# A change to a kernel

A Trainium2 kernel in raw Bass. Each change is traced through the code before it is run; then its result is given, and at the end why.

## The inputs

From the reference program:

~~~python
kernel_name = 'mk_seq_postln_d1_jaxref_r4_6ea376'
~~~

The reference program's inputs, by name, type and shape:

~~~text
L0_attn_x: float32 [1, 4096, 256]
L0_attn_Wqkv_w: float32 [256, 256]
L0_attn_Wqkv_b: float32 [256]
L0_attn_U: float32 [16, 32]
L0_attn_Wo_w: float32 [256, 256]
L0_ffn_w1_w: float32 [1024, 256]
L0_ffn_w1_s: float32 [1024]
L0_ffn_w2_w: float32 [1024, 256]
L0_ffn_w2_s: float32 [1024]
L0_ffn_h1_w: float32 [1024, 1024]
L0_ffn_h1_s: float32 [1024]
L0_ffn_h2_w: float32 [1024, 1024]
L0_ffn_h2_s: float32 [1024]
L0_ffn_w3_w: float32 [256, 1024]
L0_ffn_w3_s: float32 [256]
~~~

## The kernel

This version passes the check below. Parts that the changes do not touch are left out, as marked.

~~~python
import itertools
from contextlib import ExitStack
import numpy as np
import concourse.bass as bass
from concourse import mybir
F32, F32R, BF16, I32 = mybir.dt.float32, mybir.dt.float32r, mybir.dt.bfloat16, mybir.dt.int32
ALU = mybir.AluOpType
ACT = mybir.ActivationFunctionType
AX = mybir.AxisListType
P = 128
N, D, H = 4096, 256, 16
DK = D // H
HALF = DK // 2
NT = N // P
QW = 512
NQ = N // QW
TQ = QW // P
HT = NT // H
KT = N // P
DC = D // P
# ... lines 21 to 25 left out
KQ = 8
KEYS = KQ * P
QPB = KT // KQ
PAIRS = 2 * KT
NB_ALL = NQ * NBLK
SLOTS = 3
RING = 6
ROUND = 1.5 * 2.0 ** 23
EPS = 1e-5
YS = 2
XB, FB = 3, 4
WCHUNKS = (2 * DC * HID + 2 * HC * HID + HC * D) // QW
# ... lines 38 to 63 stand in the diff
           25: ((22, 1), (24, 0), (30, 3))}
LATE_BLOCKS = range(8, NB_ALL - 1)
LATE = [KT * _b + _u for _b in LATE_BLOCKS for _u in LATE_AT]
LATE_NUMBER = {_u: _k for _k, _u in enumerate(LATE)}
PLACES = {}
for _b in LATE_BLOCKS:
    for _u, _at in LATE_AT.items():
        for _what, (_v, _place) in zip((0, 1, "sums"), _at):
            PLACES.setdefault((KT * _b + _v, _place), []).append((_what, KT * _b + _u))
ACT_PAIRS = [(_u, _s) for _u in range(NB_ALL * KT) for _s in range(1 if _u in LATE_NUMBER else 2)]
# ... lines 74 to 86 left out
class Steps:
    def __init__(self, eng, sem, base=0):
        self.eng, self.sem, self.base, self.n = eng, sem, base, 0
    def did(self, ins):
        ins.then_inc(self.sem, 1)
        self.n += 1
    def settle(self):
        self.eng.wait_ge(self.sem, self.base + self.n)
def postln_block(nc, a, out):
    ctx = ExitStack()
    with ctx:
        def sb(name, shape, dt):
            return ctx.enter_context(nc.sbuf_tensor(name, shape, dt))
        def sem(name):
            return ctx.enter_context(nc.semaphore(name))
        KSD = nc.dram_tensor("KSD", (H, 2 * DK + 1, N), F32).ap()
        QSD = nc.dram_tensor("QSD", (H, 2 * DK + 2, N), F32).ap()
        ident = sb("ident", [P, P], F32)
        identb = sb("identb", [P, P], BF16)
        sgn = sb("sgn", [P, 2, DC, D], BF16)
        alpha = sb("alpha", [P, 2, D], F32)
# ... lines 108 to 112 left out
        sm = sb("sm", [P, 8, H], F32)
# ... lines 114 to 116 left out
        yq = sb("yq", [P, TQ, D], F32)
        same = sb("same", [P, QW], F32)
        flag = sb("flag", [1, 2], I32)
        epsc = sb("epsc", [P, 1], F32)
# ... lines 121 to 140 left out
        with ExitStack() as life:
# ... lines 142 to 145 left out
            PB, KSL, QSL, V17, accS, Y, LS, rl, first_y, first_x = scope(
                ("PB", [P, RING, 2 * QW], F32),
                ("KSL", [P, 2, 2, KEYS], F32R),
                ("QSL", [P, 2, 2, QW], F32R),
                ("V17", [P, NT, H, DK + 1], F32),
                ("accS", [P, QW], F32),
                ("Y", [P, YS, H, DK], F32),
                ("LS", [P, NB_ALL, H], F32),
                ("rl", [P, H], F32),
                ("first_y", [P, TQ * D], F32),
                ("first_x", [P, TQ, D], F32))
            mlp[True] = mlp_memory(True, weights)
            first_x1T = mlp[True][9]
            first_qb = first_y[:, 0:TQ * D // 2].bitcast(BF16).rearrange("p (i d) -> p i d", d=D)
# ... lines 160 to 166 stand in the diff
            ("rq", [P, TQ, H, DK], F32), ("rk", [P, TQ, H, DK], F32), ("rkT", [P, 2, QW], F32),
            ("sqq", [P, 2, QW], F32R), ("sqk", [P, 2, QW], F32R),
# ... lines 169 to 188 stand in the diff
        setup_full, setup_read = sem("setup_full"), sem("setup_read")
        q_high, k_high, q_abs, k_abs = sem("q_high"), sem("k_high"), sem("q_abs"), sem("k_abs")
        consts_ready, dve_s = sem("consts_ready"), sem("dve_s")
        q_first, consts_first = sem("q_first"), [sem(f"consts_first{k}") for k in range(2)]
        k_first = [sem(f"k_first{k}") for k in range(2)]
        q_out, k_out = [sem(f"q_out{g}") for g in range(NQ)], [sem(f"k_out{g}") for g in range(NQ)]
# ... lines 195 to 210 left out
        def wait_alone(eng, *waits):
            waits = [(sem, value if isinstance(value, int) else eng.to_reg(value)) for sem, value in waits]
            eng.wait_ge(consts_in, 16)
            for sem, value in waits:
                eng.wait_ge(sem, value)
        first, again = attempt("first", 3 * DK + 1), attempt("again", 3 * DK + 2)
# ... lines 217 to 288 left out
        def attend_act(act, at, n0, blocks, one):
            for pair in range(2 * blocks * KT):
                act.wait_ge(at["scores_ready"], n0 * PAIRS + (pair + 1 + one))
                if pair >= RING or one:
                    act.wait_ge(at["probs_free"], n0 * KT + (max(0, (pair - RING) // 2 + 1) + one))
# ... lines 294 to 296 left out
        def attend_dve(v, at, n0, blocks, one):
            sums = accS[:, :].rearrange("p (b f) -> p b f", f=VW)
            for b in range(blocks):
                s = Steps(v, at["dve_step"], n0 * 2 + (2 * b + 2 * one))
                v.wait_ge(at["probs_free"], n0 * KT + (b * KT + KT + one))
                if b > 0 or one:
                    v.wait_ge(at["y_ready"], n0 + (b + one))
                v.transpose(accS[:, :], ACC).then_inc(at["acc_saved"], 1)
# ... lines 305 to 310 left out
                v.tensor_tensor(Y[:, b % YS, :, :], sums[:, :, 0:DK], rl[:, :].unsqueeze(2).to_broadcast([P, H, DK]),
                                ALU.mult).then_inc(at["y_ready"], 1)
        y_rows = a["y"].rearrange("(n r) (q c) -> n (r q) c", n=NB_ALL, c=H * DK)
        def load_keys(sp, at, q, hb, rows=(0, 1)):
            k = q % QPB
            ks = KSD.rearrange("(s e) r k -> e r s k", e=2)
            for e in rows:
                for r0, r1, to in ((0, 2 * DK, 0), (DK, 2 * DK, 2 * DK)):
                    sp.dma_start(KSL[64 * e + to:64 * e + to + r1 - r0, q % 2, :, :].bitcast(F32),
                                 ks[e, r0:r1, 2 * hb:2 * hb + 2, k * KEYS:(k + 1) * KEYS]).then_inc(at["k_in"][q % 2], 16)
        def load_consts(sp, q, hb, came):
            ks = KSD.rearrange("(s e) r k -> e r s k", e=2)
            for e in range(2):
                sp.dma_start(KSL[64 * e + 3 * DK:64 * e + 3 * DK + 1, q % 2, :, :].bitcast(F32),
                             ks[e, 2 * DK:2 * DK + 1, 2 * hb:2 * hb + 2, 0:KEYS]).then_inc(came, 16)
        def load_queries(sp, at, b, hb, j, came=None):
            qs = QSD.rearrange("(s e) r k -> e r s k", e=2)
            for e in range(2):
                for r0, r1, to in ((0, DK, 0), (0, at["rows"] - DK, DK)):
                    sp.dma_start(QSL[64 * e + to:64 * e + to + r1 - r0, b % 2, :, :].bitcast(F32),
                                 qs[e, r0:r1, 2 * hb:2 * hb + 2, bass.ds(j * QW, QW)]).then_inc(came or at["q_in"][b % 2], 16)
        def attend_sp(sp, at, n0, j0, blocks, one):
# ... lines 333 to 344 left out
            for q in range(blocks * QPB):
                if q >= 2:
                    sp_wait(at["scores_ready"], n0 * PAIRS + ((q - 1) * 2 * KQ + one))
                load_keys(sp, at, q, q // QPB % NBLK)
                b = q // QPB
                if q % QPB == 1:
                    if b > 0:
                        spill(b - 1)
                    if b + 1 < blocks:
                        load_queries(sp, at, b + 1, (b + 1) % NBLK, j0 + (b + 1) // NBLK)
# ... lines 355 to 367 stand in the diff
                for k in range(TQ):
                    for c in range(DC):
                        ins = pe.transpose(turned[:, k * DC + c, :], qb[:, k, c * P:(c + 1) * P], identb[:, :])
            elif what == PR:
                pe.wait_ge(qT_saved, g + 1)
                for k in range(2):
                    for c in range(DC):
                        ins = pe.matmul(bank[:, k * D:(k + 1) * D], qTb[:, (2 * i + k) * DC + c, :], sgn[:, 0, c, :],
                                        start=c == 0, stop=c == DC - 1)
            elif what in (KT_, QT_):
                src, ready = (rk, rk_ready) if what == KT_ else (rq, rq_ready)
                pe.wait_ge(ready, 2 * g + 2)
                for k in range(TQ):
                    ins = pe.transpose(bank[:, k * P:(k + 1) * P], src[:, k, 8 * i:8 * i + 8, :].rearrange("p a f -> p (a f)"),
# ... lines 382 to 388 stand in the diff
                for half in range(2):
                    ins = pe.matmul(bank[0:H, :], nbk[:, half, :], src[:, half, :], start=half == 0, stop=half == 1)
            elif what == KM:
# ... lines 392 to 397 stand in the diff
                    eng.wait_ge(k_first[k], 64)
# ... lines 399 to 405 stand in the diff
            use = USE[what, i, g]
            bank = PS[:, bank_number[use], :]
            if what in (XT, KT_, KG, QT_):
                act.wait_ge(setup_full, use + 1)
                if what == XT:
                    if g:
                        act.wait_ge(setup_full, USE[PR, 1, g - 1] + 1)
                    act.copy(qTb[:, :, :].rearrange("p a b -> p (a b)"), bank.bitcast(BF16)).then_inc(qT_saved, 1)
                elif what == KT_:
                    if g:
# ... lines 416 to 430 stand in the diff
                    act.wait_ge(setup_full, USE[QN, 0, g - 1] + 1)
                act.activation(sqq[:, :, :], qhl[:, 0, :, :].bitcast(F32), ACT.Abs).then_inc(q_abs, 1)
        def quantise(v, s, g):
            m = mx[:, g % 2, :, :]
            src = xg[:, g % 2, :, :]
            v.wait_ge(x_in[g % 2], 16 * (g // 2) + 16)
            s.did(v.tensor_reduce(m[:, 0, :], src, AX.X, ALU.max, apply_absolute_value=True))
            s.settle()
            maxima(v, s, m)
            for i in range(TQ):
                ins = v.tensor_scalar(xq[:, i, :], src[:, i, :], m[:, 1, i:i + 1], 7.0, ALU.mult, ALU.mult)
            ins.then_inc(x_used, 1)
            v.wait_ge(x_used, g + 1)
            if g:
                v.wait_ge(setup_full, USE[XT, 0, g - 1] + 1)
            v.tensor_scalar(qb[:, :, :], xq[:, :, :], ROUND, -ROUND, ALU.add, ALU.add).then_inc(q_ready, 1)
            v.wait_ge(q_ready, g + 1)
        def rotate_queries(v, s, g):
# ... lines 449 to 457 left out
            if g:
                v.wait_ge(setup_full, USE[QT_, 1, g - 1] + 1)
            v.tensor_tensor(rq[:, :, :, 0:HALF], t[0], t[1], ALU.subtract).then_inc(rq_ready, 1)
            v.tensor_tensor(rq[:, :, :, HALF:DK], t[2], t[3], ALU.add).then_inc(rq_ready, 1)
        def keys_of(x):
            return x.rearrange("p i c f -> p (i c) f").rearrange("p (h k) f -> p h k f", h=TQ // HT)
        def rotate_keys(v, s, g):
# ... lines 465 to 472 left out
            for k, (x, y) in enumerate(((even, cos), (odd, sin), (even, sin), (odd, cos))):
                s.did(v.tensor_tensor(t[k], x, y, ALU.mult))
            s.settle()
            if g:
                v.wait_ge(setup_full, USE[KT_, 1, g - 1] + 1)
            v.tensor_tensor(rkv[:, :, :, 0:HALF], t[0], t[1], ALU.subtract).then_inc(rk_ready, 1)
            v.tensor_tensor(rkv[:, :, :, HALF:DK], t[2], t[3], ALU.add).then_inc(rk_ready, 1)
        def setup_dve(v, s, what, i, g):
            use = USE[what, i, g]
            bank = PS[:, bank_number[use], :]
            before = use < len(BEFORE)
# ... lines 484 to 489 stand in the diff
                    if g:
# ... lines 491 to 496 stand in the diff
                v.wait_ge(setup_full, use + 1)
                for k in range(2):
                    ins = v.scalar_tensor_tensor(xq[:, 2 * i + k, :], bank[:, k * D:(k + 1) * D],
                                                 m[:, 2, 2 * i + k:2 * i + k + 1], alpha[:, 0, :], ALU.mult, ALU.mult)
                ins.then_inc(setup_read, 1)
                if i == 1:
                    v.wait_ge(setup_read, use + 1)
                    v.tensor_tensor(V17[:, g * TQ:(g + 1) * TQ, :, 0:DK], xq[:, :, :].rearrange("p i (c f) -> p i c f", f=DK),
                                    bias[:, :].rearrange("p (c f) -> p c f", f=DK).unsqueeze(1).to_broadcast([P, TQ, H, DK]),
                                    ALU.add).then_inc(proj_saved, 1)
                    v.wait_ge(proj_saved, g + 1)
# ... lines 508 to 535 stand in the diff
                    v.wait_ge(q_out[g - 1], 80)
                v.tensor_copy(sqr[:, :], bank[0:H, :]).then_inc(setup_read, 1)
            elif what == KN:
                v.wait_ge(setup_full, use + 1)
                v.tensor_reduce(kmp[:, 2 * g:2 * g + 2], bank[0:H, :].rearrange("p (u k) -> p u k", u=2), AX.X,
                                ALU.max).then_inc(setup_read, 1)
            elif what == KM:
                v.wait_ge(setup_full, use + 1)
                v.tensor_reduce(kmp[:, H:H + 1], bank[0:H, 0:H], AX.X, ALU.max).then_inc(setup_read, 1)
                v.wait_ge(setup_read, use + 1)
# ... lines 546 to 554 stand in the diff
                    rotate_queries(v, s, n)
        def store_keys(eng, g, p, halves=(0, 1)):
# ... lines 557 to 585 stand in the diff
                             sqr[:, :].bitcast(F32)).then_inc(q_out[g], 16)
            if what == KM:
                b = g // 2
                if b == 0:
                    return
                sp.wait_ge(consts_ready, b + 1)
                store_consts(sp, b)
        def store_consts(eng, b):
            eng.dma_start(KSD[BL * b:BL * b + BL, 2 * DK:2 * DK + 1, 0:KEYS].rearrange("h a k -> (h a) k"),
                          kcr[BL * b:BL * b + BL, :].bitcast(F32)).then_inc(consts_out[b], 16)
        x_rows = a["x"].rearrange("(t p) d -> p t d", p=P)
        def load_x(sp, g):
            sp.dma_start(xg[:, g % 2, :, :], x_rows[:, g * TQ:(g + 1) * TQ, :]).then_inc(x_in[g % 2], 16)
# ... lines 599 to 615 left out
        def late_scores_pe(pe, at, unit, e):
# ... lines 617 to 620 left out
            if n == 0 and e == 0:
                pe.wait_ge(setup_read, len(USE))
# ... lines 623 to 643 left out
        def first_pe(pe, at):
# ... lines 645 to 650 left out
            pe.wait_ge(setup_read, len(BEFORE))
# ... lines 652 to 656 left out
            for unit in range(NB_ALL * KT):
# ... lines 658 to 671 left out
                if n == FIRST_W:
                    pe.wait_ge(fx1T_split, 2)
                    pe.wait_ge(least_weight, 1)
                    pe.transpose(MISC[0:1, 0:P], sm[:, 5, 1:2], ident[:, :]).then_inc(weights_T, 1)
                place(unit, 2)
                if unit % KT == 0:
                    pe.wait_ge(at["acc_saved"], unit // KT + 1)
# ... lines 679 to 698 left out
        def exponentials_dve(v, s, unit):
            k = LATE_NUMBER[unit]
            for e in range(2):
                v.wait_ge(poly_scores, 2 * k + e + 1)
                v.tensor_scalar(ey[:, e * QW:(e + 1) * QW], MISC, LOG2E, -126.0, ALU.mult, ALU.max).then_inc(poly_read, 1)
# ... lines 704 to 718 left out
            v.scalar_tensor_tensor(late_dve[k % 2], ey, POW2[0], et, ALU.add, ALU.mult).then_inc(poly_ready, 1)
            v.wait_ge(poly_ready, k + 1)
        def check_dve(v, s, n):
# ... lines 722 to 729 left out
            v.nop().then_inc(weights_checked, 1)
            if n + 1 in itertools.accumulate(WPIECES) and ready is not w_in[True][2]:
                v.nop().then_inc(ready, 1)
        def first_dve(v, s, at):
            e, c, f = Steps(v, dve_e), Steps(v, dve_w), Steps(v, dve_f)
            for unit in range(NB_ALL * KT):
# ... lines 736 to 755 left out
                if n == FIRST_W:
# ... lines 757 to 759 left out
                    v.tensor_scalar(flag[:, 1:2], sm[0:1, 6, 1:2], -1.0, 1.0, ALU.mult, ALU.add).then_inc(exact_ready, 1)
# ... lines 761 to 1028 left out
        def feed_sp(sp, exact):
# ... lines 1030 to 1035 left out
            def load_x(g):
                k = g % XB * TQ
                for s in range(4):
                    sp.dma_start(xb[s * VW:(s + 1) * VW, k:k + TQ, :], x_v[g, s]).then_inc(x_back, 16)
# ... lines 1040 to 1060 left out
        def feed_pe(pe, exact):
# ... lines 1062 to 1098 left out
            def layer23(g, l, between):
                for o in range(HC):
                    if o >= 4:
                        pe.wait_ge(read[l], g * HC + o - 3)
                    bank = o + 5 if l == 2 else 7 + o // 2
# ... lines 1104 to 1140 left out
            if exact:
                for done in (yT_ready, o_ready, x1T_ready):
                    pe.nop().then_inc(done, 1)
# ... lines 1144 to 1152 left out
        def feed_act(act, exact):
            _, _, _, SL, hf, _, _, _, hidden, x1p = mlp[exact]
            x1_whole = SL[:, :, :] if exact else x1p[:, 0, :, :]
            def sqrt(call, slots):
                act.wait_ge(var_ready, call)
                act.activation(rs[:, 0, slots[0]:slots[-1] + 1, :], mv[:, slots[0]:slots[-1] + 1, :, 1], ACT.Sqrt,
                               bias=epsc[:, :]).then_inc(std_ready, 1)
            def part_o(g):
                act.wait_ge(yT_ready, g + 1)
                act.copy(qTb[:, :, :], MISCB[:, 0:8, :]).then_inc(yT_saved, 1)
# ... lines 1163 to 1186 left out
            if exact:
                for done in (yT_saved, std_ready, x1T_saved):
                    act.nop().then_inc(done, 1)
# ... lines 1190 to 1198 left out
        def feed_dve(v, exact):
            xb, yb, qb2, SL, hf, _, _, _, hidden, x1p = mlp[exact]
            def split(sf, whole, parts, ready):
                sf.did(v.tensor_copy(parts[0], whole))
                sf.settle()
                v.tensor_tensor(parts[1], whole, parts[0], ALU.subtract).then_inc(ready, 1)
# ... lines 1205 to 1211 left out
            def part_y(sf, g):
# ... lines 1213 to 1221 left out
                v.tensor_scalar(qb2[:, :, :], yq[:, :, :], ROUND, -ROUND, ALU.add, ALU.add).then_inc(y_ready, 1)
# ... lines 1223 to 1257 left out
            def gate(sf, g):
                for o in range(HC):
                    v.wait_ge(silu_saved, g * HC + o + 1)
                    v.scalar_tensor_tensor(hf[:, o % FB, :] if exact else hidden[0][:, 0, o, :], PS[:, 2 * (o % 2) + 1, :], s12[:, 1, o:o + 1],
                                           SL[:, o % 2, :], ALU.mult, ALU.mult).then_inc((l_read if exact else l_saved)[0], 1)
# ... lines 1263 to 1265 left out
            def residual(sf, g):
                xg = xb[:, bass.ds(g % XB * TQ, TQ), :]
                v.wait_ge(l_ready[3], g + 1)
                v.tensor_tensor(yq[:, :, :], out_bank, s3[:, :].unsqueeze(1).to_broadcast([P, TQ, D]),
                                ALU.mult).then_inc(l_saved[3], 1)
# ... lines 1271 to 1291 left out
            if exact:
                for done in (y_ready, var_ready, x1_ready, x1_split):
                    v.nop().then_inc(done, 1)
# ... lines 1295 to 1301 left out
            with v.Fori(1, NQ - 1) as g:
                k = body(g, True, False, (g - 1) * K + n)
                assert k == K, k
            n += (NQ - 2) * K
            n += body(NQ - 1, False, False, n)
            norms(Steps(v, dve_f, n), NQ + 2, None, NQ - 1)
        def first_keys(eng, e):
# ... lines 1309 to 1328 stand in the diff
                    sp.wait_ge(first["y_out"][k], 16 * (NB_ALL // 2))
                sp.wait_ge(attended, 1)
                feed_sp(sp, exact)
            def again_sp(sp):
                for k in range(2):
                    sp.wait_ge(first["y_out"][k], 16 * (NB_ALL // 2))
                maxima_sp(sp)
                sp.wait_ge(again["dve_step"], 2)
                with sp.Fori(0, NQ) as j:
                    attend_sp(sp, again, j * NBLK, j, NBLK, 1)
                for k in range(2):
                    sp.wait_ge(again["y_out"][k], 16 * (NB_ALL // 2) + 1)
                first_chunk_sp(sp)
            then_mlp(sp, mlp_sp, again_sp)
# ... lines 1343 to 1348 stand in the diff
            for q in range(2):
                for h in range(BL):
                    s, e = divmod(h, 2)
                    pool.dma_start(KSL[64 * e + 3 * DK:64 * e + 3 * DK + 1, q, s, :].bitcast(F32),
                                   kcr[h:h + 1, :].bitcast(F32)).then_inc(consts_first[q], 16)
            store_consts(pool, 0)
            pool.wait_ge(setup_read, len(USE))
            pool.wait_ge(q_out[NQ - 1], 80)
            pool.wait_ge(k_out[NQ - 1], 128)
            pool.wait_ge(consts_out[NBLK - 1], 16)
            for n in range(WCHUNKS):
                pool.wait_ge(first["probs_free"], IN_RING[CHECK_UNITS[n]] - PIECES + 1)
                if n >= PIECES:
                    pool.wait_ge(weights_checked, n - PIECES + 1)
                pool.dma_start(weight_piece(True, n)[0], a["mlp"][:, n * QW:(n + 1) * QW]).then_inc(wc_in[n % PIECES], 16)
            pool.wait_ge(late_free, len(LATE))
            unit = KT * (NB_ALL - 1)
            for n in range(WCHUNKS):
                piece, ready = weight_piece(True, n)
                if ready is w_in[True][2]:
                    unit += 1
                    pool.wait_ge(first["probs_free"], IN_RING[unit])
                    pool.dma_start(piece, a["mlp"][:, n * QW:(n + 1) * QW]).then_inc(ready, 16)
            def mlp_pool(pool, exact):
                pool.wait_ge(attended, 1)
                feed_pool(pool, exact)
            then_mlp(pool, mlp_pool, lambda pool: None)
# ... lines 1376 to 1400 stand in the diff
            def again_pe(pe):
                maxima_pe(pe)
                pe.nop().then_inc(again["scores_ready"], 1)
                pe.nop().then_inc(again["probs_free"], 1)
                with pe.Fori(0, NQ) as j:
                    attend_pe(pe, again, j * NBLK, NBLK, 1)
                first_chunk_again_pe(pe)
            pe.wait_ge(sums_checked, 1)
            pe.transpose(MISC[0:1, 0:P], sm[:, 5, 0:1], ident[:, :]).then_inc(sums_T, 1)
            then_mlp(pe, feed_pe, again_pe)
        @block.scalar
        def _(act):
            for dst, src in ((ident[:, :], a["ident"]), (gblk[:, :], a["mask"]), (UTt[:, :], a["UT"])):
                act.dma_start(dst, src).then_inc(consts_in, 16)
            for dst, src in ((bias[:, :], a["bias"]), (rotk[:, :, :], a["rotk"]), (rotq[:, :, :, :], a["rotq"]),
                             (s3[:, :], a["s3"]), (s12[:, :, :], a["s12"])):
# ... lines 1417 to 1426 stand in the diff
                with act.Fori(0, NQ) as j:
                    attend_act(act, again, j * NBLK, NBLK, 1)
            then_mlp(act, feed_act, again_act)
        @block.vector
        def _(v):
            s = Steps(v, dve_p)
# ... lines 1433 to 1476 stand in the diff
            first_dve(v, s, first)
            v.wait_ge(sums_T, 1)
            v.tensor_reduce(sm[0:1, 6, 0:1], MISC[0:1, 0:P], AX.X, ALU.min).then_inc(sums_checked, 1)
            v.wait_ge(sums_checked, 2)
            v.tensor_scalar(flag[:, 0:1], sm[0:1, 6, 0:1], -1.0, 1.0, ALU.mult, ALU.add).then_inc(flag_ready, 1)
            def mlp_dve(v, exact):
                v.nop().then_inc(attended, 1)
                feed_dve(v, exact)
            def again_dve(v):
# ... lines 1486 to 1489 left out
                v.memset(ACC, 0.0).then_inc(again["acc_saved"], 2)
                v.nop().then_inc(again["y_ready"], 1)
                for k in range(YS):
                    v.nop().then_inc(again["y_out"][k], 1)
# ... lines 1494 to 1497 left out
def kernel(**inputs):
# ... lines 1499 to 1507 left out
    rq = rot_tables(p[:, None] + P * np.arange(NT)[None, :])
    rk = rot_tables(H * (p[:, None, None] + P * np.arange(HT)[None, :, None]) + np.arange(H)[None, None, :])
    def rows(w, n):
# ... lines 1511 to 1538 left out
~~~

## The check

Each version is built for the chip and then run in the instruction-level simulator with its race detector on. The run must end, and the outputs must be finite and agree with the reference within bounds. A version can fail by a data race, a semaphore race, a deadlock, NaN or inf, wrong values, a read of memory that it has not written, or a refusal by the build. The simulator fills memory that was never written with NaN and refuses most reads of bytes that still belong to an earlier tile. The race detector takes semaphore waits and drains, with what follows from them, as order. Queue order serves between TensorE's matmuls and transposes, except in the row-tile case below; on another engine it does not order a compute instruction's write after an earlier compute instruction's read, whatever the distance. It also counts as data races, when nothing orders them, two engines on one PSUM bank and 32-partition quadrant, reads included; two matmuls from different row tiles of one tiling mode into one bank and quadrant; and two Pool instructions in which different Q7 cores both read or both write the same 16 partitions, the cores being counted from each operand's start partition. A wait on an engine's compute instruction covers its earlier compute instructions. Most reads of SBUF or PSUM bytes last written under another tensor's name are refused, padding included.

## Change 1, to the kernel above

~~~diff
--- before.py
+++ after.py
@@ -38,26 +38,26 @@
 SUM_LOW, SUM_HIGH = 1e-26, 1e37
 SHIFT = 0.04
 WPIECES = [2 * DC * HID // QW, HC * HID // QW, HC * HID // QW, HC * D // QW]
-XT, PR, KT_, KG, KN, KM, QT_, QN = "XT", "PR", "KT", "KG", "KN", "KM", "QT", "QN"
-BEFORE = [(XT, 0, 0), (PR, 0, 0), (PR, 1, 0), (KT_, 0, 0), (KT_, 1, 0), (XT, 0, 1), (KG, 0, 0), (KG, 1, 0),
-          (QT_, 0, 0), (QT_, 1, 0), (PR, 0, 1), (PR, 1, 1), (KN, 0, 0), (QN, 0, 0), (KT_, 0, 1), (KT_, 1, 1),
-          (KG, 0, 1), (KG, 1, 1), (KN, 0, 1), (KM, 0, 1), (XT, 0, 2), (PR, 0, 2), (PR, 1, 2)]
+XT, PR, KT_, KG, KN, KM, QT_, QN, WS, WT = "XT", "PR", "KT", "KG", "KN", "KM", "QT", "QN", "WS", "WT"
+BEFORE = [(XT, 0, 0), (PR, 0, 0), (PR, 1, 0), (XT, 0, 1), (PR, 0, 1), (PR, 1, 1), (KT_, 0, 0), (KT_, 1, 0), (KG, 0, 0),
+          (KG, 1, 0), (KN, 0, 0), (QT_, 0, 0), (QT_, 1, 0), (QN, 0, 0), (KT_, 0, 1), (KT_, 1, 1), (KG, 0, 1), (KG, 1, 1),
+          (KN, 0, 1), (KM, 0, 1)]
 VISITS = ((XT, 0, 2), (PR, 0, 4), (PR, 1, 6), (QT_, 0, 12), (QT_, 1, 14), (QN, 0, 17), (KT_, 0, 19), (KT_, 1, 21),
           (KG, 0, 24), (KG, 1, 26), (KN, 0, 29), (KM, 0, 33))
-SETUP_AT = {3: (QT_, 0, 1), 5: (QT_, 1, 1), 8: (QN, 0, 1)}
+SETUP_AT = {3: (QT_, 0, 1), 5: (QT_, 1, 1), 8: (QN, 0, 1), 11: (WS, 0, 0), 16: (WT, 0, 0)}
 for _g in range(2, NQ):
     for _what, _i, _u in VISITS:
         if (_what, _i, _g) not in BEFORE and (_what != KM or _g % 2):
             assert _u + KT * (_g - 2) not in SETUP_AT
             SETUP_AT[_u + KT * (_g - 2)] = (_what, _i, _g)
-AFTER = {(PR, 1, 0): [("keys", 0), ("quantise", 1), ("queries", 0)], (PR, 1, 1): [("keys", 1)],
-         (QN, 0, 0): [("quantise", 2)], (PR, 1, 2): [("queries", 1)], (QT_, 1, 1): [("queries", 2)]}
+AFTER = {(PR, 1, 0): [("keys", 0)], (PR, 1, 1): [("queries", 0)], (KT_, 1, 0): [("keys", 1)],
+         (KM, 0, 1): [("quantise", 2), ("queries", 1)]}
 for _g in range(2, NQ):
     AFTER[QT_, 1, _g] = [("keys", _g)]
-    if _g > 2:
-        AFTER[PR, 1, _g] = [("queries", _g)]
+    AFTER[PR, 1, _g] = [("queries", _g)]
     if _g < NQ - 1:
         AFTER[KG, 1, _g] = [("quantise", _g + 1)]
+AFTER[QN, 0, 1] = [("means", 0)]
 USE = {_v: _k for _k, _v in enumerate(BEFORE + [SETUP_AT[_u] for _u in sorted(SETUP_AT)])}
 assert len(USE) == len(BEFORE) + len(SETUP_AT)
 LATE_AT = {1: ((0, 1), (2, 1), (11, 3)), 11: ((5, 1), (9, 1), (19, 1)), 14: ((12, 3), (17, 1), (26, 0)),
@@ -160,7 +160,7 @@
             MK, MQ, mrow = scope(("MK", [P, N], F32R), ("MQ", [P, N], F32R), ("mrow", [P, 2, P], F32R))
         with ExitStack() as life:
             mlp[False] = mlp_memory(False, weight_tiles(life, False))
-        (TD, TP, xg, xq, qb, rq, rk, rkT, sqq, sqk, qhl, khl, sqr, kcr, rotq, rotk, bias, UTt, gblk, ones, nbk,
+        (TD, TP, xg, xq, qb, rq, rk, rkT, sqq, sqk, qhl, khl, sqr, kcr, rotq, rotk, bias, UTt, gblk, gblk_1, ones, nbk,
          kmp) = scope(
             ("TD", [P, 4 * QW], F32), ("TP", [P, 4 * QW], F32),
             ("xg", [P, 2, TQ, D], F32), ("xq", [P, TQ, D], F32), ("qb", [P, TQ, D], BF16),
@@ -169,20 +169,26 @@
             ("qhl", [P, 2, 2, QW], F32R), ("khl", [P, 2, 2, QW], F32R),
             ("sqr", [H, QW], F32R), ("kcr", [H, KEYS], F32R),
             ("rotq", [P, 2, NT, HALF], F32), ("rotk", [P, 2, HT * H * HALF], F32), ("bias", [P, D], F32),
-            ("UTt", [2 * DK, P], F32), ("gblk", [P, P], F32), ("ones", [P, KEYS], F32),
+            ("UTt", [2 * DK, P], F32), ("gblk", [P, P], F32), ("gblk_1", [P, P], F32), ("ones", [P, KEYS], F32),
             ("nbk", [P, 2, H], F32R), ("kmp", [H, 4 * H], F32))
         PS = ctx.enter_context(nc.psum_tensor("PS", [P, 8, QW], F32))
         ACC, MISC = PS[:, 6, :], PS[:, 7, :]
         MISCB = MISC.bitcast(BF16).rearrange("p (a b) -> p a b", b=P)
         SGNB = PS[:, 4, :].bitcast(BF16).rearrange("p (a b) -> p a b", b=P)
-        W = TD[:, 0:1024].rearrange("p (w c d) -> p w c d", w=2, d=D)
-        WA = TD[:, 1024:2048].rearrange("p (w c d) -> p w c d", w=2, d=D)
-        WB = TP[:, 0:1024].rearrange("p (w c d) -> p w c d", w=2, d=D)
-        WSG = TP[:, 1024:1536].bitcast(BF16).rearrange("p (w c d) -> p w c d", w=2, d=D)
+        flat = yq[:, :, :].rearrange("p i d -> p (i d)")
+        W = [w.rearrange("p (c d) -> p c d", d=D) for w in (TD[:, 0:512], flat[:, 0:512])]
+        WA = [w.rearrange("p (c d) -> p c d", d=D) for w in (TD[:, 512:1024], flat[:, 512:1024])]
+        WB = [w.rearrange("p (c d) -> p c d", d=D) for w in (TP[:, 0:512], same[:, :])]
+        WSG = [w.bitcast(BF16).rearrange("p (c d) -> p c d", d=D) for w in (TP[:, 512:768], accS[:, 0:256])]
+        khl_1 = [w.bitcast(F32R).rearrange("p (i k) -> p i k", k=QW) for w in (
+            first_y[:, :], first_x[:, :, :].rearrange("p i d -> p (i d)"))]
+        khl_0 = [khl[:, p, :, :] for p in range(2)]
+        qhl_0 = [qhl[:, p, :, :] for p in range(2)]
         wc = [yq[:, :, :].rearrange("p i d -> p (i d)")[:, k * QW:(k + 1) * QW] for k in range(2)]
         wc16 = [qTb[:, 4 * k:4 * k + 4, :].rearrange("p a b -> p (a b)") for k in range(2)]
-        consts_in, tables_in, weights_in, x_in = sem("consts_in"), sem("tables_in"), sem("weights_in"), [sem(f"x_in{k}") for k in range(2)]
-        dve_set, pe_set = sem("dve_set"), sem("pe_set")
+        consts_in, tables_in, weights_in, x_in = (sem("consts_in"), sem("tables_in"), [sem(f"weights_in{k}") for k in range(2)],
+                                                  [sem(f"x_in{k}") for k in range(2)])
+        dve_set, pe_set, pool_set, dve_o = sem("dve_set"), sem("pe_set"), sem("pool_set"), sem("dve_o")
         dve_p, dve_c = sem("dve_p"), sem("dve_c")
         x_used, q_ready, proj_saved, qT_saved = sem("x_used"), sem("q_ready"), sem("proj_saved"), sem("qT_saved")
         rq_ready, rk_ready, rk_saved = sem("rq_ready"), sem("rk_ready"), sem("rk_saved")
@@ -355,13 +361,50 @@
             spill(blocks - 1)
         BANKS = (7, 0, 1, 2, 3, 4, 5)
         bank_number = {use: BANKS[use % len(BANKS)] if use < len(BEFORE) else 7 for use in USE.values()}
+        O_MEANS, O_SIGNS = 4, 11
+        S_MEANS, S_SIGNS = 4, 10
         bank_before = {use: max([k for k in range(use) if bank_number[k] == bank_number[use]], default=-1)
                        for use in USE.values()}
+        def means_pe(pe, k, total, rows):
+            pe.matmul(total, ones[:, 0:P], sm[:, 0, k * DC:(k + 1) * DC], start=True, stop=True)
+            for c in range(DC):
+                ins = pe.matmul(rows[:, c * P:(c + 1) * P], ones[:, 0:P], accS[:, c * P:(c + 1) * P], start=True, stop=True)
+            return ins
+        def signs_pe(pe, k, turned):
+            for c in range(DC):
+                for r in range(DC):
+                    ins = pe.transpose(turned[:, c * 2 + r, :], WSG[k][:, r, c * P:(c + 1) * P], identb[:, :])
+            return ins
+        def sums_dve(v, s, k):
+            v.wait_ge(weights_in[k], 16)
+            s.did(v.tensor_reduce(sm[:, 0, k * DC:(k + 1) * DC], W[k], AX.X, ALU.add, apply_absolute_value=True))
+            s.settle()
+            s.did(v.tensor_scalar(sm[:, 1, k * DC:(k + 1) * DC], sm[:, 0, k * DC:(k + 1) * DC], 1.0 / D, None, ALU.mult))
+            s.settle()
+            for c in range(DC):
+                s.did(v.tensor_scalar(accS[:, c * P:(c + 1) * P], ident[:, :], sm[:, 1, k * DC + c:k * DC + c + 1], None,
+                                      ALU.mult))
+        def signs_dve(v, s, k, total):
+            s.did(v.tensor_reduce(sm[:, 2, k:k + 1], total, AX.X, ALU.add))
+            s.settle()
+            s.did(v.tensor_scalar(sm[:, 3, k:k + 1], sm[:, 2, k:k + 1], 0.05 / (D * D), None, ALU.mult))
+            s.did(v.tensor_scalar(sm[:, 3, 2 + k:3 + k], sm[:, 2, k:k + 1], -0.05 / (D * D), None, ALU.mult))
+            s.settle()
+            s.did(v.tensor_scalar(WA[k], W[k], sm[:, 3, k:k + 1], None, ALU.is_ge))
+            s.did(v.tensor_scalar(WB[k], W[k], sm[:, 3, 2 + k:3 + k], None, ALU.is_le))
+            s.settle()
+            s.did(v.tensor_tensor(WSG[k], WA[k], WB[k], ALU.subtract))
         def setup_pe(pe, what, i, g):
             use = USE[what, i, g]
             bank = PS[:, bank_number[use], :]
             if bank_before[use] >= 0:
                 pe.wait_ge(setup_read, bank_before[use] + 1)
+            if what == WS:
+                pe.wait_ge(dve_o, O_MEANS)
+                ins = means_pe(pe, 1, bank[:, 0:DC], bank[:, D:2 * D])
+            if what == WT:
+                pe.wait_ge(dve_o, O_SIGNS)
+                ins = signs_pe(pe, 1, bank.bitcast(BF16).rearrange("p (a b) -> p a b", b=P))
             if what == XT:
                 pe.wait_ge(q_ready, g + 1)
                 turned = bank.bitcast(BF16).rearrange("p (a b) -> p a b", b=P)
@@ -382,7 +425,7 @@
                                        ident[:, :])
             elif what == KG:
                 pe.wait_ge(rk_saved, 2 * g + i + 1)
-                ins = pe.matmul(bank, gblk[:, :], rkT[:, i, :], start=True, stop=True)
+                ins = pe.matmul(bank, gblk_1[:, :], rkT[:, i, :], start=True, stop=True)
             elif what in (KN, QN):
                 src, ready = (sqk, k_abs) if what == KN else (sqq, q_abs)
                 pe.wait_ge(ready, g + 1)
@@ -392,6 +435,10 @@
                 pe.wait_ge(setup_read, USE[KN, 0, g] + 1)
                 ins = pe.transpose(bank[0:H, 0:H], kmp[:, 0:H], ident[0:H, 0:H])
             ins.then_inc(setup_full, 1)
+        def parts_of(what, g):
+            if what == KG:
+                return khl_1 if g == 1 else khl_0
+            return qhl_0
         def keys_stored(eng, g):
             if g == 1:
                 for k in range(2):
@@ -399,7 +446,8 @@
             eng.wait_ge(k_out[g], 64 if g == 1 else 128)
         def stored_before(eng, what, g):
             if what == KG:
-                keys_stored(eng, g - 1)
+                if g > 1:
+                    keys_stored(eng, g - 1 if g > 2 else 0)
             else:
                 eng.wait_ge(q_out[g - 1], 80)
         def setup_act(act, what, i, g):
@@ -416,15 +464,15 @@
                         act.wait_ge(setup_full, USE[KG, i, g - 1] + 1)
                     act.copy(rkT[:, i, :], bank).then_inc(rk_saved, 1)
                 else:
-                    hl, high = (khl, k_high) if what == KG else (qhl, q_high)
+                    high = k_high if what == KG else q_high
                     if i == 0 and g:
                         stored_before(act, what, g)
-                    act.copy(hl[:, 0, i, :], bank).then_inc(high, 1)
+                    act.copy(parts_of(what, g)[0][:, i, :], bank).then_inc(high, 1)
             if what == KG and i == 1:
                 act.wait_ge(k_high, 2 * g + 2)
                 if g:
                     act.wait_ge(setup_full, USE[KN, 0, g - 1] + 1)
-                act.activation(sqk[:, :, :], khl[:, 0, :, :].bitcast(F32), ACT.Abs).then_inc(k_abs, 1)
+                act.activation(sqk[:, :, :], parts_of(KG, g)[0].bitcast(F32), ACT.Abs).then_inc(k_abs, 1)
             if what == QT_ and i == 1:
                 act.wait_ge(q_high, 2 * g + 2)
                 if g:
@@ -484,6 +532,7 @@
             if what == XT:
                 if before:
                     v.wait_ge(qT_saved, g + 1)
+                    v.wait_ge(setup_read, use)
                     v.nop().then_inc(setup_read, 1)
                 else:
                     v.wait_ge(setup_full, use + 1)
@@ -491,6 +540,7 @@
                         v.wait_ge(setup_full, USE[PR, 1, g - 1] + 1)
                     v.tensor_copy(qTb[:, :, :].rearrange("p a b -> p (a b)"), bank.bitcast(BF16)).then_inc(qT_saved, 1)
                     v.wait_ge(qT_saved, g + 1)
+                    v.wait_ge(setup_read, use)
                     v.nop().then_inc(setup_read, 1)
             elif what == PR:
                 m = mx[:, g % 2, :, :]
@@ -508,28 +558,29 @@
             elif what == KT_:
                 if before:
                     v.wait_ge(rk_saved, 2 * g + i + 1)
+                    v.wait_ge(setup_read, use)
                     v.nop().then_inc(setup_read, 1)
                 else:
                     v.wait_ge(setup_full, use + 1)
                     v.tensor_copy(rkT[:, i, :], bank).then_inc(rk_saved, 1)
                     v.wait_ge(rk_saved, 2 * g + i + 1)
+                    v.wait_ge(setup_read, use)
                     v.nop().then_inc(setup_read, 1)
             elif what in (KG, QT_):
-                hl, high = (khl, k_high) if what == KG else (qhl, q_high)
+                (hi, lo), high = parts_of(what, g), k_high if what == KG else q_high
                 v.wait_ge(setup_full, use + 1)
                 if i == 0 and g:
                     stored_before(v, what, g)
                     v.wait_ge(k_abs if what == KG else q_abs, g)
                 if not before:
-                    v.tensor_copy(hl[:, 0, i, :], bank).then_inc(high, 1)
+                    v.tensor_copy(hi[:, i, :], bank).then_inc(high, 1)
                 v.wait_ge(high, 2 * g + i + 1)
-                v.tensor_tensor(hl[:, 1, i, :], bank, hl[:, 0, i, :].bitcast(F32), ALU.subtract).then_inc(setup_read, 1)
+                v.tensor_tensor(lo[:, i, :], bank, hi[:, i, :].bitcast(F32), ALU.subtract).then_inc(setup_read, 1)
                 if not before and i == 1:
                     sq, there, total = (sqk, k_abs, KN) if what == KG else (sqq, q_abs, QN)
                     if g:
                         v.wait_ge(setup_full, USE[total, 0, g - 1] + 1)
-                    v.scalar_tensor_tensor(sq[:, :, :], hl[:, 0, :, :].bitcast(F32), -1.0, hl[:, 0, :, :].bitcast(F32),
-                                           ALU.mult, ALU.max).then_inc(there, 1)
+                    v.scalar_tensor_tensor(sq[:, :, :], hi.bitcast(F32), -1.0, hi.bitcast(F32), ALU.mult, ALU.max).then_inc(there, 1)
             elif what == QN:
                 v.wait_ge(setup_full, use + 1)
                 if g:
@@ -546,9 +597,24 @@
                 if g > 1:
                     v.wait_ge(consts_out[g // 2 - 1], 16)
                 v.tensor_scalar(kcr[:, :], ones[0:H, :], kmp[:, H:H + 1], -SHIFT, ALU.mult, ALU.mult).then_inc(consts_ready, 1)
+            elif what == WS:
+                s_o = Steps(v, dve_o)
+                s_o.n = O_MEANS
+                v.wait_ge(setup_full, use + 1)
+                s_o.did(v.tensor_copy(alpha[:, 1, :], bank[:, D:2 * D]))
+                signs_dve(v, s_o, 1, bank[:, 0:DC])
+                s_o.settle()
+                v.wait_ge(setup_read, use)
+                v.nop().then_inc(setup_read, 1)
+            elif what == WT:
+                v.wait_ge(setup_full, use + 1)
+                v.tensor_copy(sgn[:, 1, :, :].rearrange("p c d -> p (c d)"),
+                              bank.bitcast(BF16)[:, 0:DC * D]).then_inc(setup_read, 1)
             for task, n in AFTER.get((what, i, g), []):
                 if task == "quantise":
                     quantise(v, s, n)
+                elif task == "means":
+                    sums_dve(v, Steps(v, dve_o), 1)
                 elif task == "keys":
                     rotate_keys(v, s, n)
                 else:
@@ -557,29 +623,28 @@
             for half in halves:
                 for u in range(2):
                     eng.dma_start(KSD[2 * g + u, (1 - p) * DK:(2 - p) * DK, half * (N // 2):(half + 1) * (N // 2)].rearrange(
-                        "f (c k) -> c f k", c=8), khl[:, p, half, u * 256:(u + 1) * 256].bitcast(F32)).then_inc(k_out[g], 16)
+                        "f (c k) -> c f k", c=8), parts_of(KG, g)[p][:, half, u * 256:(u + 1) * 256].bitcast(F32)).then_inc(k_out[g], 16)
         def store_first_keys(eng, p, q):
             for u in range(2):
                 eng.dma_start(KSD[2 + u, (1 - p) * DK:(2 - p) * DK, q * KEYS:(q + 1) * KEYS].rearrange(
-                    "f (c k) -> c f k", c=4), khl[64 * q:64 * q + 64, p, 0, u * 256:(u + 1) * 256].bitcast(F32)).then_inc(
+                    "f (c k) -> c f k", c=4), khl_1[p][64 * q:64 * q + 64, 0, u * 256:(u + 1) * 256].bitcast(F32)).then_inc(
                         k_first[q], 16)
+        def store_queries(eng, g, p):
+            for half in range(2):
+                eng.dma_start(QSD[8 * half:8 * half + 8, p * DK:(p + 1) * DK, g * QW:(g + 1) * QW],
+                              qhl[:, p, half, :].bitcast(F32)).then_inc(q_out[g], 16)
         def store_setup(sp, what, i, g):
-            if what == XT and g + 1 < NQ and g:
+            if what == XT and g + 1 < NQ:
                 sp.wait_ge(x_used, g)
                 load_x(sp, g + 1)
             if what == KG and i == 1:
                 sp.wait_ge(setup_read, USE[KG, 1, g] + 1)
-                if g == 1:
-                    store_first_keys(sp, 1, 0)
-                else:
-                    for p in range(2):
-                        store_keys(sp, g, p)
+                for p in range(2):
+                    store_keys(sp, g, p)
             if what == QT_ and i == 1:
                 sp.wait_ge(setup_read, USE[QT_, 1, g] + 1)
                 for p in range(2):
-                    for half in range(2):
-                        sp.dma_start(QSD[8 * half:8 * half + 8, p * DK:(p + 1) * DK, g * QW:(g + 1) * QW],
-                                     qhl[:, p, half, :].bitcast(F32)).then_inc(q_out[g], 16)
+                    store_queries(sp, g, p)
             if what == QN:
                 sp.wait_ge(setup_read, USE[QN, 0, g] + 1)
                 sp.dma_start(QSD[:, 2 * DK:2 * DK + 1, g * QW:(g + 1) * QW].rearrange("h a k -> (h a) k"),
@@ -1309,20 +1374,31 @@
             eng.wait_ge(k_out[0], 128)
             eng.wait_ge(k_first[0], 64)
             load_keys(eng, first, 0, 0, (e,))
-            store_first_keys(eng, 1 - e, 1)
-            store_keys(eng, 1, 1 - e, (1,))
         @block.sync
         def _(sp):
             load_x(sp, 0)
-            for k, w in enumerate(("Wqkv", "Wo")):
-                sp.dma_start(W[:, k, :, :], a[w].rearrange("(c p) d -> p c d", p=P)).then_inc(weights_in, 16)
+            sp.dma_start(W[0], a["Wqkv"].rearrange("(c p) d -> p c d", p=P)).then_inc(weights_in[0], 16)
             load_x(sp, 1)
-            for v in BEFORE:
-                store_setup(sp, *v)
-                if v == (KG, 1, 1):
-                    first_keys(sp, 0)
-                    sp.wait_ge(k_first[1], 64)
-                    load_keys(sp, first, 1, 0)
+            sp.dma_start(W[1], a["Wo"].rearrange("(c p) d -> p c d", p=P)).then_inc(weights_in[1], 16)
+            sp.wait_ge(x_used, 1)
+            load_x(sp, 2)
+            sp.wait_ge(k_high, 2)
+            store_keys(sp, 0, 0)
+            sp.wait_ge(q_high, 2)
+            store_queries(sp, 0, 0)
+            sp.wait_ge(setup_read, USE[KG, 1, 0] + 1)
+            store_keys(sp, 0, 1)
+            sp.wait_ge(setup_read, USE[QT_, 1, 0] + 1)
+            store_queries(sp, 0, 1)
+            store_setup(sp, QN, 0, 0)
+            sp.wait_ge(setup_read, USE[KG, 0, 1] + 1)
+            store_first_keys(sp, 1, 0)
+            store_first_keys(sp, 1, 1)
+            first_keys(sp, 0)
+            sp.wait_ge(setup_read, USE[KG, 1, 1] + 1)
+            store_keys(sp, 1, 1, (1,))
+            sp.wait_ge(k_first[1], 64)
+            load_keys(sp, first, 1, 0)
             first_sp(sp, first)
             def mlp_sp(sp, exact):
                 for k in range(2):
@@ -1343,6 +1419,10 @@
             sp.wait_ge(stored, 64 * NQ)
         @block.gpsimd
         def _(pool):
+            pool.memset(ones[:, :], 1.0).then_inc(pool_set, 1)
+            pool.memset(nbk[:, :, :].bitcast(F32), 0.0).then_inc(pool_set, 1)
+            pool.memset(V17[:, :, :, DK:DK + 1], 1.0).then_inc(pool_set, 1)
+            pool.memset(kmp[:, :], 0.0).then_inc(pool_set, 1)
             pool.wait_ge(q_out[0], 80)
             load_queries(pool, first, 0, 0, 0, q_first)
             pool.wait_ge(consts_ready, 1)
@@ -1376,25 +1456,15 @@
         @block.tensor
         def _(pe):
             pe.wait_ge(consts_in, 16 * 3)
+            pe.wait_ge(pool_set, 4)
+            pe.matmul(PS[:, 3, 0:P], UTt[:, :], UTt[:, :], start=True, stop=True).then_inc(pe_set, 1)
+            pe.wait_ge(dve_s, S_MEANS)
+            means_pe(pe, 0, PS[:, 0, 0:DC], PS[:, 1, 0:D]).then_inc(pe_set, 1)
             pe.wait_ge(dve_set, 1)
             setup_pe(pe, *BEFORE[0])
-            pe.wait_ge(dve_set, 3)
-            ins = pe.matmul(PS[:, 0, 0:2 * DC], ones[:, 0:P], sm[:, 0, 0:2 * DC], start=True, stop=True)
-            ins.then_inc(pe_set, 1)
-            pe.wait_ge(dve_set, 7)
-            for k in range(2):
-                for c in range(DC):
-                    ins = pe.matmul(PS[:, 1 + k, c * P:(c + 1) * P], ones[:, 0:P], accS[:, (k * DC + c) * P:(k * DC + c + 1) * P],
-                                    start=True, stop=True)
-            ins.then_inc(pe_set, 1)
-            pe.matmul(PS[:, 3, 0:P], UTt[:, :], UTt[:, :], start=True, stop=True).then_inc(pe_set, 1)
-            pe.wait_ge(dve_set, 8)
-            for k in range(2):
-                for c in range(DC):
-                    for r in range(DC):
-                        ins = pe.transpose(SGNB[:, k * 4 + c * 2 + r, :], WSG[:, k, r, c * P:(c + 1) * P], identb[:, :])
-            ins.then_inc(pe_set, 1)
-            pe.wait_ge(dve_set, 13)
+            pe.wait_ge(dve_s, S_SIGNS)
+            signs_pe(pe, 0, SGNB).then_inc(pe_set, 1)
+            pe.wait_ge(dve_set, 4)
             for v in BEFORE[1:]:
                 setup_pe(pe, *v)
             first_pe(pe, first)
@@ -1417,10 +1487,11 @@
                 act.dma_start(dst, src).then_inc(tables_in, 16)
             for v in BEFORE:
                 setup_act(act, *v)
-                if v == (KG, 1, 1):
+                if v == (KG, 0, 1):
                     store_first_keys(act, 0, 0)
-                if v == (XT, 0, 2):
-                    first_keys(act, 1)
+            store_first_keys(act, 0, 1)
+            store_keys(act, 1, 0, (1,))
+            first_keys(act, 1)
             first_act(act, first)
             def again_act(act):
                 act.nop().then_inc(again["probs_ready"], 1)
@@ -1433,44 +1504,26 @@
             v.wait_ge(consts_in, 16 * 3)
             v.tensor_copy(identb[:, :], ident[:, :]).then_inc(dve_set, 1)
             at_first = Steps(v, dve_s)
-            quantise(v, at_first, 0)
-            v.memset(ones[:, :], 1.0).then_inc(dve_set, 1)
-            v.wait_ge(weights_in, 32)
-            v.tensor_reduce(sm[:, 0, 0:2 * DC], W.rearrange("p w c d -> p (w c) d"), AX.X, ALU.add,
-                            apply_absolute_value=True).then_inc(dve_set, 1)
-            s.did(v.memset(epsc[:, :], EPS))
-            s.did(v.memset(V17[:, :, :, DK:DK + 1], 1.0))
-            s.did(v.memset(nbk[:, :, :].bitcast(F32), 0.0))
-            s.did(v.memset(kmp[:, :], 0.0))
-            v.wait_ge(dve_set, 3)
-            s.did(v.tensor_scalar(sm[:, 1, 0:4], sm[:, 0, 0:4], 1.0 / D, None, ALU.mult))
-            s.settle()
-            for k in range(4):
-                v.tensor_scalar(accS[:, k * P:(k + 1) * P], ident[:, :], sm[:, 1, k:k + 1], None, ALU.mult).then_inc(dve_set, 1)
-            v.wait_ge(pe_set, 1)
-            s.did(v.tensor_reduce(sm[:, 2, 0:2], PS[:, 0, 0:4].rearrange("p (w c) -> p w c", w=2), AX.X, ALU.add))
-            s.settle()
-            s.did(v.tensor_scalar(sm[:, 3, 0:2], sm[:, 2, 0:2], 0.05 / (D * D), None, ALU.mult))
-            s.did(v.tensor_scalar(sm[:, 3, 2:4], sm[:, 2, 0:2], -0.05 / (D * D), None, ALU.mult))
-            s.settle()
-            for k in range(2):
-                s.did(v.tensor_scalar(WA[:, k, :, :], W[:, k, :, :], sm[:, 3, k:k + 1], None, ALU.is_ge))
-                s.did(v.tensor_scalar(WB[:, k, :, :], W[:, k, :, :], sm[:, 3, 2 + k:3 + k], None, ALU.is_le))
-            s.settle()
-            v.tensor_tensor(WSG, WA, WB, ALU.subtract).then_inc(dve_set, 1)
+            sums_dve(v, at_first, 0)
+            assert at_first.n == S_MEANS
+            quantise(v, s, 0)
+            v.wait_ge(pe_set, 2)
+            signs_dve(v, at_first, 0, PS[:, 0, 0:DC])
+            assert at_first.n == S_SIGNS
+            v.tensor_copy(alpha[:, 0, :], PS[:, 1, 0:D]).then_inc(dve_set, 1)
+            v.tensor_tensor(gblk_1[:, :], PS[:, 3, 0:P], gblk[:, :], ALU.mult).then_inc(dve_set, 1)
+            v.wait_ge(pe_set, 3)
+            v.tensor_copy(sgn[:, 0, :, :].rearrange("p c d -> p (c d)"),
+                          SGNB[:, 0:4, :].rearrange("p a b -> p (a b)")).then_inc(dve_set, 1)
+            v.wait_ge(dve_set, 4)
+            quantise(v, s, 1)
+            v.wait_ge(pool_set, 4)
             for half in range(2):
                 s.did(v.tensor_scalar(nbk[:, half, 8 * half:8 * half + 8], gblk[:, 0:P:DK], DK ** 0.5, None, ALU.mult))
-            s.settle()
-            v.wait_ge(pe_set, 4)
-            v.tensor_copy(alpha[:, 0, :], PS[:, 1, 0:D]).then_inc(dve_set, 1)
-            v.tensor_copy(alpha[:, 1, :], PS[:, 2, 0:D]).then_inc(dve_set, 1)
-            v.tensor_tensor(gblk[:, :], PS[:, 3, 0:P], gblk[:, :], ALU.mult).then_inc(dve_set, 1)
-            v.tensor_copy(sgn[:, :, :, :].rearrange("p w c d -> p (w c d)"),
-                          SGNB[:, 0:8, :].rearrange("p a b -> p (a b)")).then_inc(dve_set, 1)
-            v.memset(ACC, 0.0).then_inc(dve_set, 1)
-            v.wait_ge(dve_set, 13)
+            s.did(v.memset(epsc[:, :], EPS))
+            s.did(v.memset(ACC, 0.0))
+            s.settle()
             v.wait_ge(tables_in, 16 * 5)
-            s = at_first
             for k in BEFORE:
                 setup_dve(v, s, *k)
             v.nop().then_inc(first["acc_saved"], 1)
~~~

### Trace

1. Hunks, in order.
- Schedule: new `WS`/`WT` entries at units 11 and 16, `BEFORE` reordered and cut to 20 entries, `AFTER` reordered, `("means", 0)` added after (QN,0,1).
- Memory: `gblk_1` [P,P] is added. `W/WA/WB/WSG` become lists, index 1 living in `yq`, `same` and `accS`. `khl_1` views `first_y` and `first_x`.
- Semaphores: `weights_in[2]`, `pool_set` and `dve_o` are new.
- Helpers: `means_pe`, `signs_pe`, `sums_dve`, `signs_dve`, with `O_*` and `S_*` counts. KG reads `gblk_1`.
- `parts_of` chooses `khl_1` for keys of g=1. `stored_before` drops its wait at g=1 and waits on g=0 at g=2.
- DVE nops now wait on `setup_read`; WS and WT branches are added.
- Stores: `store_queries` is split out, the SP prologue is written by hand, and `first_keys` is shortened.
- Pool performs four memsets. The PE prologue is reordered.
- ACT: `store_first_keys(act, 0, 0)` moves from after (KG,1,1) to after (KG,0,1); more stores follow the loop.
- DVE prologue is rewritten.

2. Do the step counts agree? `sums_dve` counts 1+1+2 = 4, which is `S_MEANS`. `signs_dve` counts 1+2+2+1 = 6, giving 10 = `S_SIGNS`. For weight 1: 4, one alpha copy, then 6 = 11 = `O_SIGNS`. `dve_set` rises through identb 1, alpha 2, gblk_1 3, sgn 4, and PE waits for 4. `pe_set` rises 1 (UTt), 2 (means), 3 (signs); DVE waits for 2 and 3. All close.

3. Can the prologue deadlock? DVE does `sums_dve`, then `quantise(v, s, 0)`, then waits `pe_set` 2. PE needs `pool_set` 4 and `dve_s` 4 for that, both available. PE then issues XT(0,0), needing `q_ready` 1, already produced. `quantise(v, s, 1)` waits for `setup_full` 1 from XT(0,0). SP's `load_x(sp, 2)` waits `x_used` 1, from quantise 0. No cycle appears.

4. PSUM in the prologue: means write banks 0 and 1, UTt bank 3, XT(0,0) bank 7, signs bank 4. DVE reads 0, 1 and 3 after `pe_set` 2, and 4 after `pe_set` 3. Setup matmuls into those banks follow `dve_set` 4. `memset(ACC)` touches bank 6, which is not in `BANKS`. No collision here.

5. Is `accS` safe as both diagonal and `WSG[1]`? Weight 0's diagonal is read by PE before `pe_set` 2, which DVE waits for before `sums_dve(..., 1)`. `WSG[1]` is written after `setup_full` for WS, so the diagonal has been read. WT is at unit 16, ahead of the block-0 transpose into `accS` after unit 31. Closed on the printed lines.

6. `W[1]` and `WA[1]` in `yq`: Pool's weight DMAs wait `pool.wait_ge(setup_read, len(USE))`, which covers WT. Weight 1's SP load is followed by `v.wait_ge(weights_in[k], 16)`. Other users of `same` are left out.

7. Key parts of g=0 and g=2 use `khl`: at g=2 the wait is `keys_stored(eng, 0)`, `k_out[0]` ≥ 128, from 8 DMAs of 16. That matches. g=1 writes `khl_1`, which nothing earlier in setup writes, so removing its wait leaves no reader behind. `k_first[q]` gets two DMAs from each of ACT and SP, 64; `k_out[1]` gets 64. Counts match.

8. SP stores. `store_keys(sp, 0, 0)` follows `sp.wait_ge(k_high, 2)`, covering both copies into `khl[:,0]`. `store_queries(sp, 0, 0)` follows `q_high` 2. The low parts wait on `setup_read` of KG and QT_. `store_first_keys(sp, 1, 0)` and `(sp, 1, 1)` wait `USE[KG, 0, 1] + 1`, enough for `khl_1[1]` half 0. Each SP store waits on its producer.

9. ACT stores. Trip (KG,0,1) of the ACT loop issues
`act.copy(parts_of(what, g)[0][:, i, :], bank).then_inc(high, 1)`, writing `khl_1[0][:, 0, :]`, bytes of `first_y[:, 0:512]`, and raising `k_high` from 2 to 3. Next comes `if v == (KG, 0, 1): store_first_keys(act, 0, 0)`. It starts two DMAs reading `khl_1[0][0:64, 0, u*256:(u+1)*256]`. Does something on ACT wait for `k_high` ≥ 3 in between?

10. `store_first_keys` contains only `eng.dma_start(...)`. In `setup_act`, `act.wait_ge(k_high, 2 * g + 2)` sits under `if what == KG and i == 1`, so it is skipped for i=0. ACT's latest `k_high` wait is for 2, at (KG,1,0), covering only g=0. The `setup_full` wait at entry concerns PE's matmul, not this copy. The old placement after (KG,1,1) had the `k_high` ≥ 4 wait in front; the move left that behind.

11. Could ACT's queue order suffice? The Trainium skill's PSUM page separates sequencer work from engine work: the sequencer waits only for dispatch of earlier instructions, and completion is signalled by an increment on the producing instruction. The DMA page places any semaphore wait on the issuing sequencer before dispatch, and DMA engines wait for nothing. So the DMAs can read `first_y` while the copy is still writing it. No wait or drain orders the pair, so the detector has a write and a read of the same bytes unordered on any schedule.

12. The second store, `store_first_keys(act, 0, 1)` after the loop, follows (KG,1,1), whose wait covers `k_high` 4. `store_keys(act, 1, 0, (1,))` reads half 1 and is covered by the same wait. Only the first store is bare.

13. Pool memsets: `kmp`, `nbk` and the V17 ones column are awaited by DVE through `pool_set` 4 before their DVE users, and `ones` by PE. Legal.

14. Weighing: counts, banks and slots close. The finding is the SBUF pair in steps 9 to 11, reached during setup and independent of timing. The forecast is a data race between ACT's copy into `khl_1[0]` and ACT's own DMA out of it.

Verdict before the run: it fails with a data race (chance of passing: 6 in 100).

### Result

The version failed with a data race.

~~~text
RaceCondition: Single-core race (core 0)
READ(first_y) without proper synchronization with prior op WRITE(first_y) which is Activation instruction #21, but this READ is only synchronized with Activation instructions through #19. The current op is SDMA packets on HWDGE queue of Activation (qActDynamicHW) engines 0,1,2,3 (#8 on engine 0).
Prior Instruction I-20037 : ACT TensorCopy wait:S[setup_full]>=17 out=[dt.float32r@first_y_set:[[1024, 128], [1, 512]]] in=[dt.float32@PS_set+512:[[4096, 128], [1, 512]]]  update:S[k_high]++1
Current Instruction I-20038 : ACT DMACopy out=[dt.float32@KSD_set+335872:[[256, 4], [4096, 16], [1, 256]]] in=[dt.float32@first_y_set:[[1024, 64], [1, 1], [1, 256]]] queue=qActDynamicHW mode=Copy oob_is_err=True cce_op=AluOpType.bypass single_packet=False ant_dge_precooked=False  update:S[k_first0]+=16
~~~

## Trying a fix

Step 10 found it. Instruction #21, ACT's copy into `first_y`, raises `k_high` to 3. The reading DMA on qActDynamicHW is synchronized only through #19. The repair needs a wait for 3 before `store_first_keys(act, 0, 0)`; the other printed key stores already have theirs.

~~~diff
--- before.py
+++ after.py
@@ -1489,4 +1489,5 @@
                 setup_act(act, *v)
                 if v == (KG, 0, 1):
+                    act.wait_ge(k_high, 3)
                     store_first_keys(act, 0, 0)
             store_first_keys(act, 0, 1)
~~~

The three increments of `k_high` up to this point come from ACT's copies for (KG,0,0), (KG,1,0) and (KG,0,1), so 3 is reached without help from another engine and cannot deadlock. The fourth is issued by ACT after the wait, so it is no semaphore race. The early store stays early. What remains is a second fault in left-out users of `first_y`, `first_x` or `same`; the printed stores and counts close, so passing is likely. Chance of passing: 82 in 100.

The patched version passed the check.

The run confirms that one wait removes the race and uncovers no second fault in the simulator; the patched version was not run on a chip. The patch cures the fault: it orders the DMA after the copy whose bytes it reads, and adds no more order than that needs. The store stays ahead of (KG, 1, 1), and no other printed place needs mending.

## Why change 1 failed

The deciding rule is in the skill pages: the sequencer waits only for the dispatch of earlier engine instructions, and DMA engines wait on no semaphore, so a wait that covers the copy, on its own increment or on one that follows from its completion, or an explicit drain, must stand before the DMA is issued. Before the change, the store came after (KG, 1, 1), behind that trip's wait for `k_high` 4. With the store moved ahead of that wait, a chip could store stale key parts in `KSD` (not run).

The trace in hindsight. The forecast of a data race was right, and steps 9 and 10 decided it. The recounts hold: 4, 10 and 11 for the step constants, 128 for `k_out[0]`, 64 each for `k_first` and `k_out[1]`. Step 5 (the block-0 transpose into `accS`) rested partly on left-out lines, and step 6 left the other users of `same` open. Since the patched version passed with only the one wait added, those doubts and step 12's claim about the other ACT stores are settled for the simulator, not for the chip.

To carry over. When a DMA is moved earlier on the engine that computes its source, look between the two for a wait or a drain that covers that write, such as a wait on its own increment or on that of a later compute instruction of the same engine. A wait taken only in a later trip (`i == 1`) no longer protects it.
